# A change to a kernel

A Trainium2 kernel in raw Bass. Each change is traced through the code before it is run; then its result is given, and at the end why.

## The inputs

From the reference program:

~~~python
kernel_name = 'mk_conv_attn_hybrid_d2_conv_nhwc384_r4_0fae6f'
~~~

The reference program's inputs, by name, type and shape:

~~~text
x: float32 [8, 32, 32, 96]
L0_conv_qkv_w: float32 [96, 288]
L0_conv_qkv_b: float32 [288]
L0_conv_proj_w: float32 [96, 96]
L0_conv_proj_b: float32 [96]
L0_conv_rel_pos_h: float32 [63, 16]
L0_conv_rel_pos_w: float32 [63, 16]
L1_attn_w_attn: float32 [96, 288]
L1_attn_w_proj: float32 [96, 96]
L1_ffn_gate_w: float32 [96, 4]
L1_ffn_gate_b: float32 [4]
L1_ffn_w1: float32 [4, 96, 384]
L1_ffn_b1: float32 [4, 384]
L1_ffn_w2: float32 [4, 384, 96]
L1_ffn_b2: float32 [4, 96]
~~~

## The kernel

This version passes the check below. Parts that the changes do not touch are left out, as marked.

~~~python
from contextlib import ExitStack
import concourse.bass as bass
from concourse import mybir
F32 = mybir.dt.float32
F32R = mybir.dt.float32r
BF16 = mybir.dt.bfloat16
ALU = mybir.AluOpType
ACT = mybir.ActivationFunctionType
AX = mybir.AxisListType.X
B, HS, WS, C = 8, 32, 32, 96
T = HS * WS
NH, HD = 6, 16
P = 128
NT = T // P
HALF = 512
NC = T // HALF
PAIRS = NH // 2
NE, HID = 4, 384
HJ = HID // P
# ... lines 20 to 24 left out
REL_STEP = 4
REL_FILLS = HS // REL_STEP
ATT_FILLS = NH * NT
Q_SLOTS = (0, 0, 1, 1, 0, 2)
K_SLOTS = (0, 1, 0, 1, 2, 0)
# ... lines 30 to 35 stand in the diff
    return [(h, t, kc) for h in heads for t in range(NT) for kc in range(NC) if max_cols(layer, t, kc)]
MAX_STEPS = {"attn0": max_steps(0, range(2, NH)), "attn1": max_steps(1, range(2, NH)), "lead": max_steps(0, range(2))}
# ... lines 38 to 50 stand in the diff
    if stage in ("gn", "qkv0", "rel"):
        return kind in ("first", "second", "body")
    if stage in ("attn1", "turn", "norm", "a"):
        return kind != "first"
    return kind != "last"
def parts(kind):
    return [p for p in ("rel", "a", "next_mix") if there(p, kind)]
# ... lines 58 to 61 left out
def fills(stage, kind):
    return [x for x in steps(stage, kind) if x[0] in ("up", "rel", "max", "res", "tr", "qk", "val", "val0")]
def by_act(what):
    return what[0] in ("up", "tr", "val", "val0")
_ATT = {"attn0": 1, "attn1": 1}
_PROJ = {"norm": 1, "next_mix": 1}
_DEN = {"turn": 1, "next_mix": 1}
_GN = {"p_gn": 1, "gn": 1}
_QKV0 = {"p_qkv0": 1, "qkv0": 1}
_LEVELS = {"p_qkv0": 2, "qkv0": 2, "next_mix": 2}
_NORMS = {**_GN, **_PROJ}
INCS = {
# ... lines 74 to 81 stand in the diff
    "y_full": {"a": NE},
    "o_free": {s: PAIRS for s in _ATT},
    "lvl1": _LEVELS, "lvl2": _LEVELS, "lvl3": {"p_qkv0": 2, "qkv0": 2, "next_mix": 1},
    "lvl3_k1": {"next_mix": 1}, "wide3": {"p_qkv0": 2, "qkv0": 2},
    "spill_q": {"p_qkv0": 32, "qkv0": 32, "next_mix": 16}, "spill_k": {"p_qkv0": 32, "qkv0": 32, "next_mix": 16},
    "qr_in": {"p_qkv0": 96, "qkv0": 96}, "ab_in": {"p_qkv0": 384, "qkv0": 384},
    "l1_in": {"next_mix": 192}, "l1_first": {"next_mix": 192},
# ... lines 89 to 92 left out
    "h_used": {"a": NE * (HJ - 1)},
# ... lines 94 to 96 left out
    "pool_chain": {"turn": 4},
    "dve_chain": {"p_gn": 8, "gn": 8, "norm": 8, "a": 12, "next_mix": 10},
}
# ... lines 100 to 106 stand in the diff
        return "first"
    return "body" if not isinstance(it, int) else {0: "second", B - 2: "pre"}.get(it, "last")
def incs(sem, stage, kind):
    table = INCS[sem]
# ... lines 111 to 113 left out
def before(sem, stage, kind):
    return sum(incs(sem, s, kind) for s in STAGES[:STAGES.index(stage)])
# ... lines 116 to 118 left out
def upto(sem, it, stage, n):
    kind = kind_of(it)
    here = START + before(sem, stage, kind) + n
    if it is None:
        return here
    here += total(sem, "first")
    if kind == "second":
        return here
    if kind == "last":
# ... lines 128 to 134 stand in the diff
    return kind_of(it) in ("first", "second", "body")
def next_lead(it):
    return kind_of(it) != "last"
def t_slot(stage, n):
    return n % 2
# ... lines 140 to 143 left out
def build(nc, x_tok, x_t, consts, hots, masks, w_qkv0, b_qkv0, w_p0, b_p0, rel_h, rel_w, w_qkv1, w_p1, gate_w, gate_b,
          w1, b1, w2, b2, out):
    with ExitStack() as ctx:
# ... lines 147 to 150 left out
        sems = {n: ctx.enter_context(nc.semaphore(n)) for n in INCS}
# ... lines 152 to 159 left out
        t_full = sems["t_full"]
# ... lines 161 to 166 left out
        lvl3 = sems["lvl3"]
# ... lines 168 to 170 left out
        spill_q = sems["spill_q"]
        spill_k = sems["spill_k"]
        qr_in = sems["qr_in"]
        ab_in = sems["ab_in"]
# ... lines 175 to 185 left out
        il0 = sems["il0"]
        att_ready = sems["att_ready"]
        xn_tok_ready = sems["xn_tok_ready"]
# ... lines 189 to 195 stand in the diff
        const_in = ctx.enter_context(nc.semaphore("const_in"))
        setup = ctx.enter_context(nc.semaphore("setup"))
        first_x = ctx.enter_context(nc.semaphore("first_x"))
# ... lines 199 to 201 left out
        ident_b = sb("ident_b", [P, P], BF16)
        mask_q = sb("mask_q", [P, P], BF16)
        mask_k = sb("mask_k", [P, P], BF16)
# ... lines 205 to 221 left out
        split = sb("split", [C, 2, 3, T], BF16)
        resid = sb("resid", [C, T])
        qr = sb("qr", [C + 1, NH, T], BF16)
        kr = sb("kr", [C + 1, NH, T], BF16)
        qa = sb("qa", [P, NH, T], BF16)
        ka = sb("ka", [P, NH, T], BF16)
        qb = sb("qb", [C + 1, NH, T], F32R)
        kb = sb("kb", [C + 1, NH, T], F32R)
# ... lines 230 to 254 left out
        psT = ps("psT", [P, 2, T])
# ... lines 256 to 258 left out
        scr = nc.dram_tensor("scr", [C, 2, 3, T], BF16).ap()
        scr32 = nc.dram_tensor("scr32", [C, 4, T], F32).ap()
        scr_d = scr.rearrange("(h d) s l t -> d s l h t", d=HD)
# ... lines 262 to 276 left out
        def _(sp):
            for sem in sems.values():
                sp.sem_inc(sem, START)
            for dst, src in loads:
                sp.dma_start(dst, src).then_inc(const_in, 16)
            def fill_slots(dst, src_d, s, slots, heads, done):
                for n, l in enumerate(slots):
                    sp.dma_start(dst[n * HD:(n + 1) * HD, heads, :], src_d[:, s, l, heads]).then_inc(done, 16)
            def gather(it, layer, p):
                sp.wait_ge(o_free, upto("o_free", it, f"attn{layer}", p + 1))
                for hh in range(2):
                    for c in range(NC):
                        h, j = 2 * p + hh, 32 * (2 * hh + c)
# ... lines 290 to 307 stand in the diff
                fill_slots(ka, scr_d, 1, K_SLOTS[:4], heads, ab_in)
                for n in range(2):
                    rows = slice(64 + n * HD, 64 + (n + 1) * HD)
                    sp.dma_start(qb_raw[rows, heads, :], scr32_d[:, n, heads]).then_inc(ab_in, 16)
                    sp.dma_start(kb_raw[rows, heads, :], scr32_d[:, 3 - n, heads]).then_inc(ab_in, 16)
            def slots1(it):
                sp.wait_ge(lvl3, upto("lvl3", it, "mix", 1))
                sp.dma_start(scr1[:, 0], split[:, 0]).then_inc(spill_q, 16)
                sp.wait_ge(lvl3_k1, upto("lvl3_k1", it, "mix", 1))
                sp.dma_start(scr1[:, 1], split[:, 1]).then_inc(spill_k, 16)
                sp.wait_ge(spill_q, upto("spill_q", it, "mix", 16))
                fill_slots(qr, scr1_d, 0, Q_SLOTS, slice(0, 2), l1_first)
                sp.wait_ge(spill_k, upto("spill_k", it, "mix", 16))
# ... lines 321 to 323 left out
            def load_x(row):
                sp.dma_start(xg[0:C, :], x_t[row]).then_inc(xt_in, 16)
            def attention1(it):
                if next_layer0(it):
                    load_x(it + 2)
                for p in range(PAIRS):
                    gather(it, 1, p)
            def attention0(it, row):
                sp.wait_ge(t_free, upto("t_free", it, "attn0", 0))
# ... lines 333 to 342 stand in the diff
                    operands0(slice(4, NH))
                slots1(it)
            def store(it, row):
                sp.wait_ge(y_free, upto("y_free", it, "mix", NE))
                sp.dma_start(out[row], x2[:, :, :]).then_inc(out_done, 16)
            sp.wait_ge(setup, n_setup)
# ... lines 349 to 356 stand in the diff
            attention1(0)
            attention0(0, 1)
            store(0, 0)
            with sp.Fori(1, B - 2) as it:
# ... lines 361 to 368 left out
            sp.wait_ge(out_done, START + 16 * B)
            sp.wait_ge(xt_in, START + 16 * (B - 1))
        @block.tensor
        def _(pe):
            mm = nc.tensor.matmul
            def take_t(it, stage, n):
                pe.wait_ge(t_free, upto("t_free", it, stage, n - 1))
                return psT[:, t_slot(stage, n), :]
            def take_mixed(it, stage, what):
                all_fills = fills(stage, kind_of(it))
                n = all_fills.index(what)
                until = all_fills[:n - 1] if n >= 2 else []
# ... lines 381 to 383 left out
                else:
                    pe.wait_ge(t_free, upto("t_free", it, stage, len(until) - act))
                return psT[:, t_slot(stage, n), :]
            def qk(layer, o, s):
                k, w, x = C + 1 - layer, wqkv[layer], (xg, xnt)[layer]
                for c in range(NC):
                    last = mm(o[0:C, c * HALF:(c + 1) * HALF], w[0:k, s * C:(s + 1) * C],
                              x[0:k, c * HALF:(c + 1) * HALF], start=True, stop=True)
                last.then_inc(t_full, 1)
            def val(layer, o, half):
                k, w, x = C + 1 - layer, wqkv[layer], (xg, xnt)[layer]
                for i in range(4):
                    t = 4 * half + i
                    last = mm(o[:, i * C:(i + 1) * C], x[0:k, t * P:(t + 1) * P], w[0:k, 2 * C:3 * C],
                              start=True, stop=True)
                last.then_inc(t_full, 1)
            def bias(o, g):
                q_cols = qr[0:C, :, :].rearrange("c h (a b) -> c h a b", b=WS)
                for i in range(REL_STEP):
# ... lines 403 to 406 left out
                    last = mm(o[HS:2 * HS, 256 * i:256 * i + NH * HS], relt[:, 1, window], q_cols[:, :, :, r],
                              start=True, stop=True)
                last.then_inc(t_full, 1)
            def max_scores(it, st, fill):
                h, t, kc = MAX_STEPS[st][fill]
                layer = 1 if st == "attn1" else 0
                n = max_cols(layer, t, kc)
                pe.wait_ge(s_free, upto("s_free", it, st, fill - 1))
                bank = psS[:, s_bank(st, fill), :]
                q, k, rows = ((qa, ka, P), (qr, kr, C))[layer]
                diagonal = layer == 1 and (t + 1) * P <= (kc + 1) * HALF
                last = mm(bank[:, 0:n], q[0:rows, h, t * P:(t + 1) * P], k[0:rows, h, kc * HALF:kc * HALF + n],
                          start=True, stop=not diagonal)
                if diagonal:
                    last = mm(bank[:, n - P:n], ident_b[:, :], mask_q[:, :], start=False, stop=True)
                last.then_inc(s_full, 1)
            def transpose_max(it, layer, p):
                ms, n = att_m(layer, p)
                if layer == 1 and p == 0:
                    pe.wait_ge(t_free, upto("t_free", it, ms, 0))
                else:
                    pe.wait_ge(rowmax, upto("rowmax", it, ms, p if layer else n + 1))
                pe.wait_ge(m_free, upto("m_free", it, ms, n))
                mm(psM[0:2 * NT, 0:P], mrow[:, p % 2, :], ident, is_transpose=True, start=True,
# ... lines 431 to 451 stand in the diff
                        pe.wait_ge(o_free, upto("o_free", it, st, p))
                    for hh in range(2):
                        ts, n = att_t(layer, (p * NT + kt) * 2 + hh)
                        pe.wait_ge(t_free, upto("t_free", it, ts, n + 1))
                        for c in range(NC):
                            a, j = max(q0, c * HALF), 32 * (2 * hh + c)
                            if a >= (c + 1) * HALF:
                                continue
                            end = NT if layer == 0 else (c + 1) * HALF // P
                            last = mm(psO[j:j + 2 * HD, a - c * HALF:HALF], v[:, kt, 2 * p + hh, :],
                                      probs[:, (2 * kt + hh) % 4, a:(c + 1) * HALF], start=kt == 0, stop=kt == end - 1)
                        last.then_inc(p_used, 1)
                n = PER_PAIR[layer]
                lead = layer == 1 and next_lead(it)
                if layer == 1:
                    pe.wait_ge(y_free, upto("y_free", it, st, 0))
                    transpose_max(it, 1, 0)
                    pe.wait_ge(l1_in, upto("l1_in", it, "attn1", 0))
                    for fill in range(LEAD):
# ... lines 471 to 498 stand in the diff
                        elif kt == NT - 2 and lead:
                            transpose_max(it, 0, 0)
                        if layer == 0 and p == PAIRS - 1 and it is not None:
                            if kt == 1:
                                res_norm(it)
                            elif kt == NT - 2:
                                tr_norm(it)
                    values(p, NT - 1)
            def res_norm(it):
                pe.wait_ge(att_ready, upto("att_ready", it, "turn", 1))
                for b in range(NC):
                    pe.wait_ge(s_free, upto("s_free", it, "norm", b - 1))
                    for i in range(4):
                        t = 4 * b + i
                        last = mm(psS[:, b, i * C:(i + 1) * C], att[0:C, t * P:(t + 1) * P], wp[1][:, :], start=True,
                                  stop=True)
                    last.then_inc(s_full, 1)
            def tr_norm(it):
                pe.wait_ge(xn_tok_ready, upto("xn_tok_ready", it, "norm", 1))
                for b in range(NC):
                    pe.wait_ge(s_free, upto("s_free", it, "norm", b + 1))
                    for i in range(4):
                        last = mm(psS[0:C, b, i * P:(i + 1) * P], xn_tok[:, 4 * b + i, :], ident, is_transpose=True,
                                  start=True, stop=True)
                    last.then_inc(s_full, 1)
            def res(it, stage, layer):
# ... lines 525 to 527 left out
                for t in range(NT):
                    a = (t // 4) * HALF + (t % 4) * C
                    last = mm(o[:, a:a + C], att[0:k, t * P:(t + 1) * P], wp[layer][0:k, :], start=True, stop=True)
                last.then_inc(t_full, 1)
            def tr(it, stage, layer):
                pe.wait_ge(xn_tok_ready, upto("xn_tok_ready", it, stage, 1))
                o = take_mixed(it, stage, ("tr", layer))
                for t in range(NT):
                    last = mm(o[0:C, t * P:(t + 1) * P], xn_tok[:, t, :], ident, is_transpose=True, start=True,
                              stop=True)
                last.then_inc(t_full, 1)
            def gate_scores(it):
                pe.wait_ge(s_free, upto("s_free", it, "mix", 0))
                pe.wait_ge(m_free, upto("m_free", it, "mix", 0))
                for t in range(NT):
# ... lines 543 to 548 stand in the diff
                    last = mm(o[:, c * HALF:(c + 1) * HALF], w1s[:, a:a + P], xf[:, c * HALF:(c + 1) * HALF],
                              start=True, stop=True)
                last.then_inc(t_full, 1)
            def down(it, stage, n):
                x, j = divmod(n, HJ)
                if j == 0:
                    pe.wait_ge(s_free, upto("s_free", it, stage, 2 * x))
                fs = fills(stage, kind_of(it))
                written = len([f for f in fs[:fs.index(("up", n)) + 1] if by_act(f)])
                pe.wait_ge(ta_free, upto("ta_free", it, stage, written))
                for c in range(NC):
                    last = mm(psS[0:C, c, :], w2s[:, n, :], hbuf[:, n % 4, c * HALF:(c + 1) * HALF], start=j == 0,
                              stop=j == HJ - 1)
                    if j == HJ - 1:
                        last.then_inc(s_full, 1)
                    elif c == NC - 1:
                        last.then_inc(h_used, 1)
            def back(it, stage, x):
                i = x
                pe.wait_ge(s_free, upto("s_free", it, stage, 2 * i + 2))
# ... lines 569 to 572 left out
                for t in range(NT):
                    last = mm(psOM[:, t // 4, (t % 4) * C:(t % 4 + 1) * C], yt[:, t * P:(t + 1) * P],
                              ident[0:C, 0:C], is_transpose=True, start=True, stop=True)
                last.then_inc(y_full, 1)
            def first_maxima(it, stage, i):
                o, (h, t) = take_mixed(it, stage, ("max", i)), divmod(i, NT)
                q, k, rows, layer = qr, kr, C, 1
                for c in range(NC):
# ... lines 581 to 584 left out
                    last = mm(o[:, c * HALF:c * HALF + n], q[0:rows, h, t * P:(t + 1) * P],
                              k[0:rows, h, c * HALF:c * HALF + n], start=True, stop=not diagonal)
                    if diagonal:
                        last = mm(o[:, c * HALF + n - P:c * HALF + n], ident_b[:, :], mask_q[:, :], start=False,
                                  stop=True)
                last.then_inc(t_full, 1)
            def mix(it):
                for what, n in steps("mix", kind_of(it)):
# ... lines 593 to 596 left out
                    elif what == "rel":
                        if n == 0:
                            pe.wait_ge(qr_in, upto("qr_in", it, "mix", 0))
# ... lines 600 to 610 left out
                    elif what == "qk":
                        if n == 0:
                            fs = fills("mix", kind_of(it))
                            written = len([f for f in fs[:fs.index(("tr", 0)) + 1] if by_act(f)])
                            pe.wait_ge(ta_free, upto("ta_free", it, "mix", written))
                        qk(1, take_mixed(it, "mix", ("qk", n)), n)
                    elif what == "val":
                        val(1, take_mixed(it, "mix", ("val", n)), n)
                    elif what == "max":
                        if n == 0:
                            pe.wait_ge(l1_first, upto("l1_first", it, "mix", 192))
                        first_maxima(it, "mix", n)
# ... lines 623 to 637 stand in the diff
                    pe.wait_ge(ta_free, upto("ta_free", it, st, 2))
            def prologue():
                group_means(None, "p_gn")
                next_qkv(None, "p_qkv0")
                pe.wait_ge(qr_in, upto("qr_in", None, "p_rel", 0))
                for g in range(REL_FILLS):
                    bias(take_t(None, "p_rel", g), g)
                group_means(None, "gn")
                pe.wait_ge(ab_in, upto("ab_in", None, "lead", 0))
                pe.wait_ge(t_free, upto("t_free", None, "lead", 0))
# ... lines 648 to 677 left out
        def _(act):
# ... lines 679 to 684 left out
            def exp_table():
                nc.scalar.preload_act_table_set("natural_log_exp_and_others")
            def levels_a(it, stage, layer, s):
                n = s if layer == 0 else fills(stage, kind_of(it)).index(("qk", s))
                if s == 0:
                    act.wait_ge(spill_q, upto("spill_q", it, stage, 0))
                    act.wait_ge(spill_k, upto("spill_k", it, stage, 0))
                act.wait_ge(t_full, upto("t_full", it, stage, n + 1))
                A(split[:, s, 0, :], psT[0:C, t_slot(stage, n), :], ACT.Copy, scale=(1.0, SCALE)[s]).then_inc(lvl1, 1)
            def keep_values(it, stage, layer, b):
                n = 2 + b if stage == "p_qkv0" else fills(stage, kind_of(it)).index(("val" if layer else "val0", b))
                act.wait_ge(t_full, upto("t_full", it, stage, n + 1))
                A(vs[layer][:, 4 * b:4 * b + 4, :, 0:HD],
# ... lines 698 to 708 stand in the diff
                A(wide[:, 2 * s, :], split[:, s, 0, :], ACT.Copy)
                act.wait_ge(lvl3, upto("lvl3", it, stage, s + 1))
                A(wide[:, 2 * s + 1, :], split[:, s, 2, :], ACT.Copy).then_inc(wide3, 1)
# ... lines 712 to 720 left out
            def attention(it, layer):
                st = f"attn{layer}"
                def evacuate(p):
                    if layer == 0 and p == 0 and it is not None:
                        act.wait_ge(att_ready, upto("att_ready", it, "attn0", 0))
                    act.wait_ge(p_used, upto("p_used", it, st, 2 * NT * (p + 1)))
                    act.wait_ge(au_in, upto("au_in", it, st, 0))
                    A(ot[:, p, :], psO, ACT.Copy).then_inc(o_free, 1)
                if layer == 1:
                    neg_max(it, 1, 0)
# ... lines 731 to 739 stand in the diff
                            ts, m = att_t(layer, n)
                            act.wait_ge(t_full, upto("t_full", it, ts, m + 1))
                            act.wait_ge(p_used, upto("p_used", it, st, max(n - 3, 0)))
                            q0 = q_from(layer, kt)
# ... lines 744 to 762 stand in the diff
                evacuate(PAIRS - 1)
            def den(it, stage):
                act.wait_ge(au_in, upto("au_in", it, stage, 0))
                act.wait_ge(lvl3, upto("lvl3", it, stage, 0))
# ... lines 767 to 769 left out
            def rel(it, stage, g, fill):
                if g == 0:
                    act.wait_ge(spill_q, upto("spill_q", it, stage, 0))
                    act.wait_ge(spill_k, upto("spill_k", it, stage, 0))
                act.wait_ge(t_full, upto("t_full", it, stage, fill + 1))
# ... lines 775 to 777 left out
            def tr(it, stage, layer):
                n = fills(stage, kind_of(it)).index(("tr", layer))
                act.wait_ge(t_full, upto("t_full", it, stage, n + 1))
                A(xnt[0:C, :], psT[0:C, t_slot(stage, n), :], ACT.Copy).then_inc(ta_free, 1)
            def gelu(it, stage, n):
                fill = fills(stage, kind_of(it)).index(("up", n))
# ... lines 784 to 787 left out
                elif done >= 0:
                    act.wait_ge(h_used, upto("h_used", it, stage, (HJ - 1) * done + used % HJ + 1))
                act.wait_ge(t_full, upto("t_full", it, stage, fill + 1))
                A(hbuf[:, n % 4, :], psT[:, t_slot(stage, fill), :], ACT.Gelu).then_inc(ta_free, 1)
            def expert_out(it, stage, x):
                i = x
                act.wait_ge(y_full, upto("y_full", it, stage, i))
                for c in range(NC):
                    act.wait_ge(s_full, upto("s_full", it, stage, 2 * i + c + 1))
                    A(yt[:, c * HALF:(c + 1) * HALF], psS[0:C, c, :], ACT.Identity,
                      bias=b2s[:, x:x + 1]).then_inc(s_free, 1)
            def mix(it):
                for what, n in steps("mix", kind_of(it)):
# ... lines 801 to 803 left out
                    elif what == "val0":
                        keep_values(it, "mix", 0, n)
                    elif what == "rel":
                        rel(it, "mix", n, fills("mix", kind_of(it)).index((what, n)))
                    elif what == "up":
                        gelu(it, "mix", n)
# ... lines 810 to 815 stand in the diff
                        rstd_guess(it, "mix", sm[:, 5, :], sm[:, 6, :], sm[:, 7, :])
                    elif what == "tr":
                        tr(it, "mix", n)
                    elif what == "qk":
                        levels_a(it, "mix", 1, n)
                    elif what == "val":
# ... lines 822 to 858 left out
        def _(pool):
# ... lines 860 to 864 left out
            def den(it):
# ... lines 866 to 889 left out
        def _(dve):
# ... lines 891 to 931 left out
            def group_stats(it, st):
# ... lines 933 to 941 left out
                link(it, st, V.tensor_tensor(gsm[:, 0:4], means, means, ALU.mult))
                V.reduce_sum(gst[:, 0:1], means, AX)
                V.reduce_sum(gsm[:, 4:5], gsm[:, 0:4], AX)
# ... lines 945 to 957 stand in the diff
            def residual(it, stage, layer, s):
                n = s if layer == 0 else fills(stage, kind_of(it)).index(("qk", s))
                dve.wait_ge(lvl1, upto("lvl1", it, stage, s + 1))
                if layer == 0 and s == 1:
# ... lines 962 to 968 stand in the diff
                    h, t, kc = MAX_STEPS[st][fill]
                    dve.wait_ge(s_full, upto("s_full", it, st, fill + 1))
                    p = h // 2
                    V.reduce_max(mx[layer][:, p % 2, (h % 2) * NT + t, kc:kc + 1],
                                 psS[:, s_bank(st, fill), 0:max_cols(layer, t, kc)], AX).then_inc(s_free, 1)
                    if (fill + 1) % PER_PAIR[layer] == 0:
                        dve.wait_ge(s_free, upto("s_free", it, st, fill + 1))
                        dve.wait_ge(m_full, upto("m_full", it, st, max(p - 1, 0)))
                        V.tensor_tensor(mrow[:, p % 2, :], mx[layer][:, p % 2, :, 0], mx[layer][:, p % 2, :, 1],
                                        ALU.max).then_inc(rowmax, 1)
            def den(it, st):
# ... lines 980 to 985 left out
            def res(it, st, layer):
                old, new = ((x0, x1), (x1, x2))[layer]
                new_b, old_b = (x[:, :, :].rearrange("p (b t) c -> p b (t c)", b=NC) for x in (new, old))
                if layer == 0:
                    dve.wait_ge(x0_in, upto("x0_in", it, st, 0))
                    n = fills(st, kind_of(it)).index(("res", layer))
                    dve.wait_ge(t_full, upto("t_full", it, st, n + 1))
                    o = psT[:, t_slot(st, n), :].rearrange("p (b r) -> p b r", b=NC)[:, :, 0:4 * C]
                    V.tensor_tensor(new_b, o, old_b, ALU.add).then_inc(t_free, 1)
                    freed = len([f for f in fills(st, kind_of(it))[:n + 1] if not by_act(f)])
                    dve.wait_ge(t_free, upto("t_free", it, st, freed))
                else:
                    dve.wait_ge(out_done, upto("out_done", it, st, 0))
                    for b in range(NC):
                        dve.wait_ge(s_full, upto("s_full", it, st, b + 1))
                        V.tensor_tensor(new_b[:, b], psS[:, b, 0:4 * C], old_b[:, b], ALU.add).then_inc(s_free, 1)
# ... lines 1002 to 1015 left out
            def nrm(it, st, layer):
# ... lines 1017 to 1049 left out
            def first_maxima(it, st, n):
                fill = fills(st, kind_of(it)).index(("max", n))
# ... lines 1052 to 1071 left out
            def rel(it, stage, g, fill):
# ... lines 1073 to 1077 left out
                ins.then_inc(t_free, 1)
            def mix(it):
                st = "mix"
                for what, n in steps(st, kind_of(it)):
# ... lines 1082 to 1096 left out
                    elif what == "lev":
                        dve.wait_ge(lvl2, upto("lvl2", it, st, 2))
                        V.tensor_tensor(split[:, 1, 2, :], res_of[1][0:C, :], split[:, 1, 1, :],
                                        ALU.subtract).then_inc(lvl3_k1, 1)
                    elif what == "max":
                        first_maxima(it, st, n)
            def attention1(it):
                per = PER_PAIR[1]
# ... lines 1105 to 1113 stand in the diff
                    maxima(it, "lead", range(len(MAX_STEPS["lead"])))
# ... lines 1115 to 1133 stand in the diff
            mix(None)
            attention1(0)
            attention0(0)
            norm(0)
# ... lines 1138 to 1200 left out
~~~

## The check

Each version is built for the chip and then run in the instruction-level simulator with its race detector on. The run must end, and the outputs must be finite and agree with the reference within bounds. A version can fail by a data race, a semaphore race, a deadlock, NaN or inf, wrong values, a read of memory that it has not written, or a refusal by the build. The simulator fills memory that was never written with NaN and refuses most reads of bytes that still belong to an earlier tile.

## Change 1, to the kernel above

~~~diff
--- before.py
+++ after.py
@@ -30,6 +30,7 @@
 C_ID, C_GRP, C_TIE, C_S1, C_S2, C_END = 0, 128, 224, 240, 241, 242
 STAGES = ("p_gn", "p_qkv0", "gn", "attn1", "p_rel", "lead", "turn", "attn0", "qkv0", "attn0b", "norm", "mix")
 LEAD = 8
+QKV_AT = 2 * NT + 2
 def max_cols(layer, t, kc):
     return max(0, min(HALF, (t + 1) * P - kc * HALF)) if layer else HALF
 def max_steps(layer, heads):
@@ -38,13 +39,13 @@
 PER_PAIR = [len(MAX_STEPS[s]) // (PAIRS - 1) for s in ("attn0", "attn1")]
 LEAD_EARLY = 8
 MAXES = [("max", i) for i in range(2 * NT)]
-MIX = ([("val0", 0), ("val0", 1)] + [("rel", g) for g in range(6)]
-       + [("ln", 0), ("gate", 0), ("up", 0), ("up", 1), ("den", 0), ("down", 0), ("up", 2), ("rel", 6), ("down", 1), ("res", 0),
-          ("up", 3), ("down", 2), ("rel", 7), ("up", 4), ("down", 3), ("nrm", 0), ("back", 0), ("up", 5), ("down", 4),
-          ("up", 6), ("tr", 0), ("down", 5), ("up", 7), ("qk", 0), ("qk", 1), ("down", 6), ("val", 0), ("lev", 0), ("val", 1),
-          ("back", 1), ("up", 8), ("down", 7), ("up", 9), ("down", 8), ("up", 10), ("back", 2), ("down", 9)]
-       + MAXES[:2] + [("up", 11)] + MAXES[2:4] + [("down", 10)] + MAXES[4:6] + [("down", 11)] + MAXES[6:8] + [("back", 3)]
-       + MAXES[8:])
+MIX = ([("val0", 0), ("val0", 1), ("rel", 0), ("up", 0), ("rel", 1), ("up", 1), ("rel", 2), ("down", 0), ("rel", 3), ("ln", 0),
+        ("up", 2), ("rel", 4), ("down", 1), ("den", 0), ("rel", 5), ("up", 3), ("res", 0), ("down", 2), ("rel", 6), ("up", 4),
+        ("nrm", 0), ("down", 3), ("rel", 7), ("tr", 0), ("up", 5), ("qk", 0), ("qk", 1), ("val", 0), ("lev", 0), ("val", 1),
+        ("up", 6), ("gate", 0), ("down", 4), ("up", 7), ("back", 0), ("down", 5), ("up", 8), ("down", 6), ("up", 9), ("down", 7),
+        ("back", 1)]
+       + MAXES[:2] + [("down", 8)] + MAXES[2:4] + [("up", 10)] + MAXES[4:6] + [("down", 9), ("back", 2)] + MAXES[6:8]
+       + [("up", 11)] + MAXES[8:10] + [("down", 10)] + MAXES[10:12] + [("down", 11), ("back", 3)] + MAXES[12:])
 def there(stage, kind):
     if stage in ("p_gn", "p_qkv0", "p_rel"):
         return kind == "first"
@@ -74,8 +75,8 @@
     "xt_in": {"gn": 16}, "x0_in": {"attn0": 16}, "out_done": {"a": 16},
     "gstat": _GN, "xnt_gn": _GN,
     "var_ready": _NORMS, "ln_var": _NORMS, "rs0": _NORMS,
-    "t_full": {"p_qkv0": 4, "attn1": ATT_FILLS, "p_rel": REL_FILLS, "attn0": 2 * NT, "qkv0": 2,
-               "attn0b": ATT_FILLS - 2 * NT, "rel": REL_FILLS + 2, "a": NE * HJ, "next_mix": 6 + 2 * NT},
+    "t_full": {"p_qkv0": 4, "attn1": ATT_FILLS, "p_rel": REL_FILLS, "attn0": QKV_AT, "qkv0": 2,
+               "attn0b": ATT_FILLS - QKV_AT, "rel": REL_FILLS + 2, "a": NE * HJ, "next_mix": 6 + 2 * NT},
     "s_full": {**{s: len(m) for s, m in MAX_STEPS.items()}, "norm": 4, "a": 2 * NE},
     "m_full": {"attn1": PAIRS, "lead": 1, "attn0": PAIRS - 1, "a": 1},
     "gsum_full": _GN, "gsum_free": _GN,
@@ -100,7 +101,8 @@
 for _r in "tsmy":
     INCS[f"{_r}_free"] = dict(INCS[f"{_r}_full"])
 INCS["ta_free"] = {"p_qkv0": 2, "rel": 2, "a": NE * HJ, "next_mix": 3}
-INCS["t_free"] |= {"p_qkv0": 2, "rel": REL_FILLS, "a": 0, "next_mix": 3 + 2 * NT}
+INCS["r_free"] = {"qkv0": 2}
+INCS["t_free"] |= {"p_qkv0": 2, "qkv0": 0, "rel": REL_FILLS, "a": 0, "next_mix": 3 + 2 * NT}
 START = 2
 def kind_of(it):
     if it is None:
@@ -128,7 +130,7 @@
         return here + total(sem, "second") + (B - 3) * PER[sem] + total(sem, "pre")
     return it * PER[sem] + (total(sem, "second") - PER[sem] + here)
 def att_t(layer, n):
-    return ("attn0b", n - 2 * NT) if layer == 0 and n >= 2 * NT else (f"attn{layer}", n)
+    return ("attn0b", n - QKV_AT) if layer == 0 and n >= QKV_AT else (f"attn{layer}", n)
 def att_m(layer, p):
     return ("attn1", p) if layer else ("attn0", p - 1) if p else ("lead", 0)
 def next_layer0(it):
@@ -189,7 +191,7 @@
         gate_max_ready = sems["gate_max_ready"]
         gate_exp_ready = sems["gate_exp_ready"]
         dve_chain = sems["dve_chain"]
-        t_free = sems["t_free"]
+        t_free, r_free = sems["t_free"], sems["r_free"]
         s_free = sems["s_free"]
         m_free = sems["m_free"]
         y_free = sems["y_free"]
@@ -290,18 +292,19 @@
                         rows, cols = slice(h * HD, (h + 1) * HD), slice(c * HALF, (c + 1) * HALF)
                         sp.dma_start(au[rows, cols], ot[j:j + HD, p, :]).then_inc(au_in, 16)
                         sp.dma_start(lb[rows, cols], ot[j + HD:j + 2 * HD, p, :]).then_inc(au_in, 16)
-            def spill_q0(it, st):
+            def spill_levels(it, st):
                 sp.wait_ge(lvl3, upto("lvl3", it, st, 1))
                 sp.dma_start(scr[:, 0], split[:, 0]).then_inc(spill_q, 16)
+                sp.wait_ge(lvl3, upto("lvl3", it, st, 2))
+                sp.dma_start(scr[:, 1], split[:, 1]).then_inc(spill_k, 16)
+                sp.wait_ge(spill_q, upto("spill_q", it, st, 16))
+                fill_slots(qr, scr_d, 0, Q_SLOTS, slice(0, NH), qr_in)
+            def spill_wide(it, st):
                 sp.wait_ge(wide3, upto("wide3", it, st, 1))
                 sp.dma_start(scr32[:, 0:2], qb_raw[0:C, 0:2, :]).then_inc(spill_q, 16)
-                sp.wait_ge(lvl3, upto("lvl3", it, st, 2))
-                sp.dma_start(scr[:, 1], split[:, 1]).then_inc(spill_k, 16)
-                sp.wait_ge(spill_q, upto("spill_q", it, st, 32))
-                fill_slots(qr, scr_d, 0, Q_SLOTS, slice(0, NH), qr_in)
-            def spill_k0(it, st):
                 sp.wait_ge(wide3, upto("wide3", it, st, 2))
                 sp.dma_start(scr32[:, 2:4], qb_raw[0:C, 2:4, :]).then_inc(spill_k, 16)
+                sp.wait_ge(spill_q, upto("spill_q", it, st, 32))
                 sp.wait_ge(spill_k, upto("spill_k", it, st, 32))
             def operands0(heads):
                 fill_slots(qa, scr_d, 0, Q_SLOTS[:4], heads, ab_in)
@@ -333,10 +336,10 @@
                 sp.dma_start(x0[:, :, :], x_tok[row]).then_inc(x0_in, 16)
                 gather(it, 0, 0)
                 if next_layer0(it):
-                    spill_q0(it, "qkv0")
+                    spill_levels(it, "qkv0")
                 gather(it, 0, 1)
                 if next_layer0(it):
-                    spill_k0(it, "qkv0")
+                    spill_wide(it, "qkv0")
                     operands0(slice(0, 4))
                 gather(it, 0, 2)
                 if next_layer0(it):
@@ -349,8 +352,8 @@
             sp.dma_start(xg[0:C, :], x_t[0]).then_inc(first_x, 16)
             sp.wait_ge(ta_free, upto("ta_free", None, "p_qkv0", 2))
             load_x(1)
-            spill_q0(None, "p_qkv0")
-            spill_k0(None, "p_qkv0")
+            spill_levels(None, "p_qkv0")
+            spill_wide(None, "p_qkv0")
             operands0(slice(0, 4))
             operands0(slice(4, NH))
             attention0(None, 0)
@@ -431,21 +434,27 @@
                    stop=True).then_inc(m_full, 1)
             def attention(it, layer):
                 st, v = f"attn{layer}", vs[layer]
-                def scores(p, kt, hh):
+                def scores(p, kt, hh, between):
                     h, q0, ks = 2 * p + hh, q_from(layer, kt), slice(kt * P, (kt + 1) * P)
-                    o = take_t(it, *att_t(layer, (p * NT + kt) * 2 + hh))
+                    ts, n = att_t(layer, (p * NT + kt) * 2 + hh)
+                    if ts == "attn0b" and n < 2 and next_layer0(it):
+                        pe.wait_ge(r_free, upto("r_free", it, "qkv0", n + 1))
+                        o = psT[:, t_slot(ts, n), :]
+                    else:
+                        o = take_t(it, ts, n)
                     for c in range(NC):
                         a, b = max(q0, c * HALF), (c + 1) * HALF
-                        if a >= b:
-                            continue
-                        if layer == 0:
-                            mm(o[:, a:b], ka[:, h, ks], qa[:, h, a:b], start=True, stop=False)
-                            last = mm(o[:, a:b], kb[:, h, ks], qb[:, h, a:b], start=False, stop=True)
-                        else:
-                            last = mm(o[:, a:b], kr[:, h, ks], qr[:, h, a:b], start=True, stop=a != q0)
-                            if a == q0:
-                                last = mm(o[:, a:a + P], ident_b[:, :], mask_k[:, :], start=False, stop=True)
-                    last.then_inc(t_full, 1)
+                        if a < b:
+                            if layer == 0:
+                                mm(o[:, a:b], ka[:, h, ks], qa[:, h, a:b], start=True, stop=False)
+                                last = mm(o[:, a:b], kb[:, h, ks], qb[:, h, a:b], start=False, stop=True)
+                            else:
+                                last = mm(o[:, a:b], kr[:, h, ks], qr[:, h, a:b], start=True, stop=a != q0)
+                                if a == q0:
+                                    last = mm(o[:, a:a + P], ident_b[:, :], mask_k[:, :], start=False, stop=True)
+                        if c == NC - 1:
+                            last.then_inc(t_full, 1)
+                        between()
                 def values(p, kt):
                     q0 = q_from(layer, kt)
                     if kt == 0:
@@ -471,28 +480,33 @@
                         max_scores(it, st, fill)
                 for p in range(PAIRS):
                     next_q = layer == 0 and p == 1 and next_layer0(it)
-                    skip = LEAD if layer == 1 and p == 0 or next_q else 0
+                    skip = LEAD if layer == 1 and p == 0 else 0
                     ahead = [(st, f) for f in range(p * n + skip, (p + 1) * n)] if p + 1 < PAIRS else []
                     if lead and p:
                         early = range(LEAD_EARLY) if p == 1 else range(LEAD_EARLY, len(MAX_STEPS["lead"]))
                         ahead += [("lead", f) for f in early]
-                    cut = [min(len(ahead), len(ahead) * i // (2 * NT - 4)) for i in range(2 * NT + 1)]
-                    if next_q:
-                        next_qkv(it, "qkv0", n)
+                    points, sent = [0], [0]
+                    def between():
+                        points[0] += 1
+                        until = min(len(ahead), len(ahead) * points[0] // (5 * (NT - 2)))
+                        for stage, fill in ahead[sent[0]:until]:
+                            if stage == "lead" and fill == 0:
+                                pe.wait_ge(ab_in, upto("ab_in", it, "lead", 0))
+                            max_scores(it, stage, fill)
+                        sent[0] = until
                     if layer == 0:
                         pe.wait_ge(negmax_in, upto("negmax_in", it, st, 16 * p))
                     else:
                         pe.wait_ge(negmax_in, upto("negmax_in", it, st, 16 * (p + 1)))
                     for kt in range(NT):
                         for hh in range(2):
-                            scores(p, kt, hh)
-                            if hh == 1 and kt >= 1:
-                                values(p, kt - 1)
-                            for stage, fill in ahead[cut[2 * kt + hh]:cut[2 * kt + hh + 1]]:
-                                if stage == "lead" and fill == 0:
-                                    pe.wait_ge(ab_in, upto("ab_in", it, "lead", 0))
-                                max_scores(it, stage, fill)
-                        if kt == 1 and layer == 1 and p == 1 and next_layer0(it):
+                            scores(p, kt, hh, between)
+                        if kt >= 1:
+                            values(p, kt - 1)
+                        between()
+                        if kt == 0 and next_q:
+                            next_qkv(it, "qkv0")
+                        if kt == 0 and layer == 1 and p == 1 and next_layer0(it):
                             group_means(it, "gn")
                         if kt == NT - 2 and p + 1 < PAIRS:
                             transpose_max(it, layer, p + 1)
@@ -543,6 +557,8 @@
                     last = mm(psM[:, t * NE:(t + 1) * NE], xf[:, t * P:(t + 1) * P], gw[:, :], start=True, stop=True)
                 last.then_inc(m_full, 1)
             def up(it, stage, n):
+                if n == 0:
+                    pe.wait_ge(s_free, upto("s_free", it, stage, 0))
                 o, (x, j) = take_mixed(it, stage, ("up", n)), divmod(n, HJ)
                 a = x * HID + j * P
                 for c in range(NC):
@@ -623,15 +639,10 @@
             def group_means(it, st):
                 pe.wait_ge(gstat, upto("gstat", it, st, 1))
                 mm(psM[0:C, 256:258], group, gst[:, :], start=True, stop=True).then_inc(gsum_full, 1)
-            def next_qkv(it, st, first=None):
-                def maxima(a, b):
-                    for fill in range(first + a, first + b) if first is not None else ():
-                        max_scores(it, "attn0", fill)
+            def next_qkv(it, st):
                 pe.wait_ge(xnt_gn, upto("xnt_gn", it, "gn" if st == "qkv0" else "p_gn", 1))
-                qk(0, take_t(it, st, 0), 0)
-                maxima(0, 2)
-                qk(0, take_t(it, st, 1), 1)
-                maxima(2, LEAD)
+                for s in range(2):
+                    qk(0, take_t(it, st, s), s)
                 if st == "p_qkv0":
                     for b in range(2):
                         val(0, take_t(it, st, 2 + b), b)
@@ -698,11 +709,14 @@
                   psT[:, t_slot(stage, n), 0:4 * C].rearrange("p (t h d) -> p t h d", t=4, h=NH),
                   ACT.Copy).then_inc(ta_free, 1)
             def levels_b(it, stage, layer, s):
-                freed = s + 1
-                if layer == 1:
-                    fs = fills(stage, kind_of(it))
-                    freed = len([f for f in fs[:fs.index(("qk", s)) + 1] if not by_act(f)])
-                act.wait_ge(t_free, upto("t_free", it, stage, freed))
+                if stage == "qkv0":
+                    act.wait_ge(r_free, upto("r_free", it, stage, s + 1))
+                else:
+                    freed = s + 1
+                    if layer == 1:
+                        fs = fills(stage, kind_of(it))
+                        freed = len([f for f in fs[:fs.index(("qk", s)) + 1] if not by_act(f)])
+                    act.wait_ge(t_free, upto("t_free", it, stage, freed))
                 A(split[:, s, 1, :], res_of[s][0:C, :], ACT.Copy).then_inc(lvl2, 1)
             def levels_c(it, stage, s):
                 act.wait_ge(lvl1, upto("lvl1", it, stage, s + 1))
@@ -731,9 +745,6 @@
                     exp_table()
                 for p in range(PAIRS):
                     next_q = layer == 0 and next_layer0(it)
-                    if next_q and p == 1:
-                        for s in range(2):
-                            levels_a(it, "qkv0", 0, s)
                     for kt in range(NT):
                         for hh in range(2):
                             n = (p * NT + kt) * 2 + hh
@@ -744,19 +755,22 @@
                             A(probs[:, n % 4, q0:T], psT[:, t_slot(ts, m), q0:T], ACT.Exp).then_inc(t_free, 1)
                         if kt == 0 and p >= 1:
                             evacuate(p - 1)
+                        if next_q and p == 1 and kt == 0:
+                            for s in range(2):
+                                levels_a(it, "qkv0", 0, s)
                         if kt == NT - 2 and p + 1 < PAIRS:
                             neg_max(it, layer, p + 1)
                         elif kt == NT - 2 and layer == 1 and next_lead(it):
                             neg_max(it, 0, 0)
-                        if kt == 1 and p == 1 and layer == 1 and next_layer0(it):
+                        if kt == 2 and p == 1 and layer == 1 and next_layer0(it):
                             rstd_guess(it, "gn", gm[:, 3:4], gm[:, 4:5], gm[:, 5:6])
                         if kt == 2 and p == 0 and layer == 0 and it is not None:
                             den(it, "turn")
                         if layer == 0 and p == PAIRS - 1 and it is not None and kt == 2:
                             rstd_guess(it, "norm", sm[:, 5, :], sm[:, 6, :], sm[:, 7, :])
-                        if next_q and p == 1 and kt in (0, 1):
-                            levels_b(it, "qkv0", 0, kt)
-                        if next_q and p == 1 and kt == 3:
+                        if next_q and p == 1 and kt in (1, 2):
+                            levels_b(it, "qkv0", 0, kt - 1)
+                        if next_q and p == 1 and kt == 4:
                             levels_c(it, "qkv0", 0)
                         if next_q and p == 2 and kt == 1:
                             levels_c(it, "qkv0", 1)
@@ -810,6 +824,7 @@
                     elif what == "down" and n % HJ == HJ - 1:
                         expert_out(it, "mix", n // HJ)
                     elif what == "ln":
+                        exp_table()
                         den(it, "mix")
                     elif what == "nrm":
                         exp_table()
@@ -945,13 +960,14 @@
                 link(it, st, V.reduce_sum(gsm[:, 5:6], sqs, AX))
                 V.scalar_tensor_tensor(out=gst[:, 1:2], in0=gsm[:, 5:6], scalar=4.0 / T, in1=gsm[:, 4:5],
                                        op0=ALU.mult, op1=ALU.add).then_inc(gstat, 1)
-            def group_norm(it, st):
+            def group_var(it, st):
                 dve.wait_ge(gsum_full, upto("gsum_full", it, st, 1))
                 V.tensor_scalar(gm[:, 0:2], psM[0:C, 256:258], 0.25, None, ALU.mult).then_inc(gsum_free, 1)
                 dve.wait_ge(gsum_free, upto("gsum_free", it, st, 1))
                 link(it, st, V.scalar_tensor_tensor(out=gm[:, 2:3], in0=gm[:, 0:1], scalar=gm[:, 0:1], in1=gm[:, 1:2],
                                                 op0=ALU.mult, op1=ALU.subtract))
                 V.tensor_scalar(gm[:, 3:4], gm[:, 2:3], -1.0, GN_EPS, ALU.mult, ALU.add).then_inc(var_ready, 1)
+            def group_norm(it, st):
                 newton(it, st, gm[:, 3:4], gm[:, 5:6], gm[:, 6:7], gm[:, 7:8])
                 V.tensor_scalar(xg[0:C, :], xg[0:C, :], gm[:, 0:1], gm[:, 7:8], ALU.subtract,
                                 ALU.mult).then_inc(xnt_gn, 1)
@@ -962,7 +978,7 @@
                     dve.wait_ge(att_ready, upto("att_ready", it, stage, 0))
                 V.scalar_tensor_tensor(out=res_of[s][0:C, :], in0=psT[0:C, t_slot(stage, n), :],
                                        scalar=(1.0, SCALE)[s], in1=split[:, s, 0, :], op0=ALU.mult,
-                                       op1=ALU.subtract).then_inc(t_free, 1)
+                                       op1=ALU.subtract).then_inc(r_free if stage == "qkv0" else t_free, 1)
             def maxima(it, st, fills):
                 layer = 1 if st == "attn1" else 0
                 for fill in fills:
@@ -1105,9 +1121,11 @@
                 maxima(it, "attn1", range(per))
                 if next_layer0(it):
                     group_stats(it, "gn")
-                    maxima(it, "attn1", range(per, per + 10))
+                    maxima(it, "attn1", range(per, per + 6))
+                    group_var(it, "gn")
+                    maxima(it, "attn1", range(per + 6, per + 22))
                     group_norm(it, "gn")
-                    maxima(it, "attn1", range(per + 10, 2 * per))
+                    maxima(it, "attn1", range(per + 22, 2 * per))
                 else:
                     maxima(it, "attn1", range(per, 2 * per))
                 if next_lead(it):
@@ -1115,19 +1133,22 @@
             def attention0(it):
                 per = PER_PAIR[0]
                 if next_layer0(it):
-                    maxima(it, "attn0", range(per + 2))
+                    ahead = per + per * 5 // (5 * (NT - 2))
+                    maxima(it, "attn0", range(ahead))
                     for s in range(2):
                         residual(it, "qkv0", 0, s)
-                    maxima(it, "attn0", range(per + 2, 2 * per))
+                    maxima(it, "attn0", range(ahead, 2 * per))
                 else:
                     maxima(it, "attn0", range(2 * per))
             group_stats(None, "p_gn")
+            group_var(None, "p_gn")
             group_norm(None, "p_gn")
             for s in range(2):
                 residual(None, "p_qkv0", 0, s)
             for g in range(REL_FILLS):
                 rel(None, "p_rel", g, g)
             group_stats(None, "gn")
+            group_var(None, "gn")
             group_norm(None, "gn")
             maxima(None, "lead", range(len(MAX_STEPS["lead"])))
             attention0(None)
~~~

### Trace

1. The hunks in order.
   - `QKV_AT` = 18 is added.
   - `MIX` is reordered.
   - `t_full` becomes attn0 18, qkv0 2, attn0b 30.
   - `r_free` (qkv0: 2) is a new semaphore, and `t_free` for qkv0 becomes 0.
   - `att_t` splits at 18.
   - SP: `spill_levels` / `spill_wide` regroup the writes of `scr`, `scr32` and `qr`.
   - PE: `scores` calls `between`, `values` comes after both halves, and `next_qkv` and `group_means` move to kt 0. `up` 0 waits on `s_free`.
   - ACT: `levels_a/b/c` and `rstd_guess` move; `exp_table` is added at "ln".
   - DVE: `group_var` is split off, `residual` increments `r_free`, and `ahead` is computed.

2. Slots of psT around the new fills. Pair 1, kt 0 is n = 16, 17, slots 0 and 1. `take_t(qkv0, 0)` waits for 18 − 1 = 17 attn0 frees, so exp 16 has left slot 0. `take_t(qkv0, 1)` waits for 18, so slot 1 is empty. attn0b n = 0 and 1 fall on slots 0 and 1, which hold q and k.
   - Can PE overwrite slot 0 while ACT or DVE reads it? It waits `r_free` 1 or 2. That comes from `residual`, which first waits `lvl1` from ACT's `levels_a`, the other reader. Both reads are ordered.
   - attn0b n = 2 waits `t_free` = 18 + 0 + 1, the exp of attn0b 0, in slot 0. The last, n = 29, waits 18 + 28. Both are right.
   - For kind "pre", `take_t(attn0b, 0)` waits 17 and the next waits 18, with no qkv0 fills between.

3. The split also answers a semaphore question: exps (ACT) and residuals (DVE) near each other no longer share `t_free`. `values(1, 0)` waits attn0 17 and 18; `values(1, 1)` waits attn0b 1 and 2, which only exps raise. `p_qkv0` keeps 2 on `t_free`, and `residual` picks `t_free` for any stage other than qkv0. `levels_b` picks the same way. The counts agree.

4. Count of maxima. `PER_PAIR[0]` = 64 // 2 = 32. At kt 0 of pair 1 `between` runs 2 + 2 + 1 = 5 times, and 32·5 // 30 = 5, so PE has issued fills up to 36. DVE: `ahead` = 32 + 160 // 30 = 37, so it drains 0..36 and then does `residual`. Equal; DVE does not wait for a fill behind PE's `r_free` wait.
   - By 30 points (end of kt 5) all 32 are sent, before `transpose_max` at kt 6 waits `rowmax`. Pair 0 reaches its total at the same place.

5. ACT side. After exps 16 and 17 it runs `evacuate(0)`, needing `p_used` 16; `values(0, 7)` was issued before pair 1. Then come both `levels_a`. PE issued both qk before waiting `r_free`, so `t_full` is met. `levels_b(0)` follows exps 18 and 19, whose fills need only `r_free`; `levels_b(1)` follows kt 2. No cycle.

6. In `scores`, is `last` defined and the increment complete? For layer 1 with q0 ≥ 512, c = 0 is skipped, yet c = 1 always has a < b, and the increment is at c = 1. Each half is 512 fp32, its own bank, so a `max_scores` between halves goes to psS and disturbs no accumulation group. The Trainium skill's PSUM page says clearing reaches only the bank written.

7. Group norm in attn1. `PER_PAIR[1]` = 48 // 2 = 24. Pair 1 has 24 + 8 = 32 ahead; kt 0 sends 5 (24..28), then `group_means` waits `gstat`, which DVE gives after fill 23. DVE then needs 24..29; fill 29 comes at point 6, in kt 1. `group_var` follows and ACT's guess at kt 2 gets `var_ready`. DVE reaches fill 45 at point 21 (672 // 30 = 22), kt 4, independent of the guess. 22 < 24, so the ranges cover 24..47 once.
   - Does the earlier `group_means` collide in psM's bank with ACT's `neg_max(1, 1)`? PE waited `negmax_in` 16·2 at the start of pair 1, after that read.
   - Does DVE's psM read meet `transpose_max(1, 2)`? That waits `rowmax` 2, after DVE's fill 47 and so after `group_var`.
   - `newton` reads gm[:, 3:4] after `rs0`, itself behind `var_ready`; maxima touch no gm.

8. SP. `spill_levels` sends scr[:, 0] (`spill_q` +16), then scr[:, 1], then waits `spill_q` 16. The wide increment is not yet issued, so only one DMA can meet the wait. `qr` is filled from s = 0 only, 6·16 = 96. Does anyone still read `qr`? Layer 0 scores use ka, qa, kb, qb, and layer 0 maxima use qa, ka; attn1's reads precede the chain leading to `lvl3`. `operands0` still follows `spill_q` 32 and `spill_k` 32.
   - SP waits `lvl3` 2 before gather(0, 1). `lvl3` 2 needs `levels_b(1)` at kt 2, and nothing up to there needs that gather in the printed waits.
   - `levels_c(0)` writes the first wide slots at kt 4 of pair 1, seemingly qb heads 0 and 1, whose scores are over; `levels_c(1)` stays in pair 2.

9. `MIX` completeness: up 0..11, down 0..11, rel 0..7, back 0..3, each once; max 0..15 in order. Every down follows its up; up 4 follows down 2, and up 11 follows down 9, enough for four `hbuf` slots.
   - ACT's `expert_out(1)` at down 5 waits `y_full` 1: back 0 precedes down 5. `expert_out(2)` at down 8 has back 1, `expert_out(3)` at down 11 has back 2. Back x waits `s_free` 2x + 2, from an earlier down.

10. up 0 now precedes gate, which used to wait for `xf`; the added `s_free` at mix 0 replaces it. gate itself keeps its waits. rel 7 still precedes qk 0 in PE, so the layer 1 fill of `qr` behind `lvl3` comes after the bias reads. val 0 takes qk 0's slot after `residual(0)`, and lev 0 needs ACT's second `lvl2`, whose own residual is already done.

11. gate now stands close before back 0, and back writes psOM, apparently including psM, which DVE reads for the gate. up 7 waits only an ACT free, so a wait inside `back` must order this. Those lines (569 to 572) are left out. Likewise gate's scratch against nrm's cannot be seen. No printed line shows a fault.

12. ACT's "ln" after a gelu: `exp_table` reloads the set with ln and exp. gate's exponential now follows gelus; the skill's ScalarE page says a pass of the back end puts a load before each activation that needs one, so values hold.

13. Weighing: the riskiest new access is PE's write of attn0b 0 and 1 over the q and k slots, closed by `pe.wait_ge(r_free, upto("r_free", it, "qkv0", n + 1))` together with `residual`'s `lvl1` wait. The remaining risk lies in unseen waits around back 0 and gate scratch. The forecast is a pass.

Verdict before the run: it passes the check (chance of passing: 80 in 100).

### Result

The version passed the check. It also gave the right result on a Trainium2 chip.

## Why change 1 passed

A near version failed with a semaphore race:

~~~text
SemaphoreRace: PE (I-1110) waits for semaphore $140 t_free >= 32, which can be met by DVE (I-9712) (incremented it to 32) and also by Activation (I-6986) (incremented it to 33): on hardware the wait may pass after either.
~~~

From that version to this one (the hunks that bear on the fault; 2 others are left out):

~~~diff
--- before.py
+++ after.py
@@ -102,5 +102,6 @@
     INCS[f"{_r}_free"] = dict(INCS[f"{_r}_full"])
 INCS["ta_free"] = {"p_qkv0": 2, "rel": 2, "a": NE * HJ, "next_mix": 3}
-INCS["t_free"] |= {"p_qkv0": 2, "rel": REL_FILLS, "a": 0, "next_mix": 3 + 2 * NT}
+INCS["r_free"] = {"qkv0": 2}
+INCS["t_free"] |= {"p_qkv0": 2, "qkv0": 0, "rel": REL_FILLS, "a": 0, "next_mix": 3 + 2 * NT}
 START = 2
 def kind_of(it):
@@ -191,5 +192,5 @@
         gate_exp_ready = sems["gate_exp_ready"]
         dve_chain = sems["dve_chain"]
-        t_free = sems["t_free"]
+        t_free, r_free = sems["t_free"], sems["r_free"]
         s_free = sems["s_free"]
         m_free = sems["m_free"]
@@ -436,5 +437,10 @@
                 def scores(p, kt, hh, between):
                     h, q0, ks = 2 * p + hh, q_from(layer, kt), slice(kt * P, (kt + 1) * P)
-                    o = take_t(it, *att_t(layer, (p * NT + kt) * 2 + hh))
+                    ts, n = att_t(layer, (p * NT + kt) * 2 + hh)
+                    if ts == "attn0b" and n < 2 and next_layer0(it):
+                        pe.wait_ge(r_free, upto("r_free", it, "qkv0", n + 1))
+                        o = psT[:, t_slot(ts, n), :]
+                    else:
+                        o = take_t(it, ts, n)
                     for c in range(NC):
                         a, b = max(q0, c * HALF), (c + 1) * HALF
@@ -702,9 +710,12 @@
                   ACT.Copy).then_inc(ta_free, 1)
             def levels_b(it, stage, layer, s):
-                freed = s + 1
-                if layer == 1:
-                    fs = fills(stage, kind_of(it))
-                    freed = len([f for f in fs[:fs.index(("qk", s)) + 1] if not by_act(f)])
-                act.wait_ge(t_free, upto("t_free", it, stage, freed))
+                if stage == "qkv0":
+                    act.wait_ge(r_free, upto("r_free", it, stage, s + 1))
+                else:
+                    freed = s + 1
+                    if layer == 1:
+                        fs = fills(stage, kind_of(it))
+                        freed = len([f for f in fs[:fs.index(("qk", s)) + 1] if not by_act(f)])
+                    act.wait_ge(t_free, upto("t_free", it, stage, freed))
                 A(split[:, s, 1, :], res_of[s][0:C, :], ACT.Copy).then_inc(lvl2, 1)
             def levels_c(it, stage, s):
@@ -968,5 +979,5 @@
                 V.scalar_tensor_tensor(out=res_of[s][0:C, :], in0=psT[0:C, t_slot(stage, n), :],
                                        scalar=(1.0, SCALE)[s], in1=split[:, s, 0, :], op0=ALU.mult,
-                                       op1=ALU.subtract).then_inc(t_free, 1)
+                                       op1=ALU.subtract).then_inc(r_free if stage == "qkv0" else t_free, 1)
             def maxima(it, st, fills):
                 layer = 1 if st == "attn1" else 0
~~~

The tightest spot is psT around the two qkv0 fills: k and q sit in both slots when attn0b fills 0 and 1 want them. DVE's `residual` frees them while ACT's `Exp` frees attention fills.

In the near version `residual` also raised `t_free`. In the first pass the count reaches 2 (START) + 2 (`p_qkv0`) + 8 (`p_rel`) + 18 (`attn0`) = 30. `take_t` for attn0b fill 0 waits for 31 (residual 0) and for fill 1 waits for 32, meant as residual 1. Once fill 0 is written, ACT can run its exp and raise the same semaphore before or after residual 1. That fits the message: `t_free >= 32`, DVE to 32, Activation to 33. The fill is likely attn0b 1; the message gives only ids. An exp could thus stand in for the residual, and PE could overwrite slot 1 too early.

This version gives the residuals `r_free` and waits `pe.wait_ge(r_free, upto("r_free", it, "qkv0", n + 1))`. With qkv0's `t_free` set to 0, attn0b fill 2 waits for 31, which only ACT's exp raises. `levels_b` waits on `r_free` as well. ACT's own reads of the slots are covered because `residual` waits for `lvl1`. The fault, a wait that either of two engines' increments can meet with no order between them, is the one in the message.

The trace in hindsight. Steps 2 and 3 decided it: `r_free` guards the slots, and "exps (ACT) and residuals (DVE) near each other no longer share `t_free`". Step 3 did not work out the colliding value, 32. The recounts hold: 17 and 18 for the qkv0 fills, 37 maxima drained, `PER_PAIR` 32 and 24, point 21 giving 22.

Step 11 rested on left-out lines (the waits inside `back`, the gate scratch). Step 7 on `neg_max`'s read, step 8 on the wide slots ("seemingly") and step 10 on the writer of `xf` also leaned on unprinted lines. The check's pass settles these doubts for the simulator; the correct chip run shows right values there, not every ordering.

To carry over. When a change lets one engine's frees fall next to another engine's frees on one counting semaphore, work out each wait's value there and ask whether the other engine's increment could arrive first; here a separate semaphore for the DVE frees closes it.
